# A change to a kernel

A Trainium2 kernel in raw Bass. Each change is traced through the code before it is run; then its result is given, and at the end why.

## The inputs

From the reference program:

~~~python
kernel_name = 'mk_flamingo_gated_d2_seqx_r8_2f1be6'
~~~

The reference program's inputs, by name, type and shape:

~~~text
x: float32 [4, 256, 128]
ctx_1024: float32 [4, 256, 128]
mask_BxS2_bf1: bool [4, 256]
g_xattn: float32 [2]
g_ffn: float32 [2]
L0_xattn_w_igate: float32 [4, 384]
L0_xattn_b_igate: float32 [4]
L0_xattn_w_fgate: float32 [4, 384]
L0_xattn_b_fgate: float32 [4]
L0_xattn_ln_weight: float32 [128]
L0_ffn_Wq: float32 [128, 2560]
L0_ffn_Wkv: float32 [128, 5120]
L0_ffn_Ws: float32 [128, 40]
L0_ffn_Wd: float32 [128, 40]
L0_ffn_Wo: float32 [64, 640]
L1_xattn_gm: float32 [128]
L1_xattn_bm: float32 [128]
L1_xattn_gl: float32 [128]
L1_xattn_bl: float32 [128]
L1_xattn_Wq: float32 [128, 1024]
L1_xattn_Wk: float32 [128, 1024]
L1_xattn_Wv: float32 [128, 1024]
L1_xattn_Wo: float32 [1024, 128]
L1_ffn_gate_w: float32 [128, 8]
L1_ffn_w1: float32 [8, 128, 512]
L1_ffn_b1: float32 [8, 512]
L1_ffn_w2: float32 [8, 512, 128]
L1_ffn_b2: float32 [8, 128]
~~~

## The kernel

This version passes the check below. Parts that the changes do not touch are left out, as marked.

~~~python
from contextlib import ExitStack
import concourse.bass as bass
from concourse import mybir
ALU = mybir.AluOpType
ACT = mybir.ActivationFunctionType
AX = mybir.AxisListType
F32 = mybir.dt.float32
F16 = mybir.dt.float16
BF16 = mybir.dt.bfloat16
U8 = mybir.dt.uint8
U32 = mybir.dt.uint32
P = 128
B, S, D = 4, 256, 128
I = S // P
# ... lines 15 to 27 left out
H2, DH2 = 16, 64
KT = 2 * S // P
HP2 = H2 // 2
INNER = H2 * DH2
# ... lines 32 to 34 left out
N_STAGE = 3
# ... lines 36 to 41 left out
        self.eng, self.sem, self.base, self.k, self.turn, self.per = eng, sem, 0, 0, 0, 0
    def loop(self, turn, per):
        self.base, self.k, self.turn, self.per = self.base + self.k, 0, turn, per
    def end_loop(self, turns):
        assert self.k == self.per, (self.k, self.per)
        self.base, self.k, self.turn, self.per = self.base + turns * self.per, 0, 0, 0
# ... lines 48 to 72 left out
def build(nc, x, ctx_in, mask, g_x, g_f, w_i, b_i, w_f, b_f, ln_w, Wq0, Wkv0, Ws, Wd, Wo0,
          gm, bm, gl, bl, Wq1, Wk1, Wv1, Wo1, gate_w, w1, b1, w2, b2, out):
    with ExitStack() as stack:
# ... lines 76 to 78 left out
        def share(arena, words, *parts):
            area = stack.enter_context(nc.sbuf_tensor(arena, [P, words], F32))
            views = []
            for at, shape, dt in parts:
# ... lines 83 to 86 left out
                assert at + used <= words, arena
                v = area[:, at:at + used]
# ... lines 89 to 98 left out
        banks = stack.enter_context(nc.psum_tensor("banks", [P, 8, 512], F32))
# ... lines 100 to 103 left out
        m.identb = sb("identb", [P, P], BF16)
        m.causal = sb("causal", [P, W0], BF16)
        m.onesb = sb("onesb", [P, P], BF16)
# ... lines 107 to 141 left out
        NV = KT * H2 * (DH2 + 1) // 2
        HALVES_AT = I * M_ROWS + 5 * W0
        m.prod, m.acc, m.v2h, m.v2l, m.ao, m.hTh, m.hTl, m.hf, *work_early = share("work", 16 * HD1,
              (0, (2, E1, HD1), F32), (2 * E1 * HD1, (3, I, HD1), F32),
              (0, (KT, H2, DH2 + 1), F16), (NV, (KT, H2, DH2 + 1), F16), (2 * NV, (I, INNER), F32),
# ... lines 147 to 165 left out
        m.ig, m.fg, m.tmp_a, m.tmp_b, m.logf, m.Ft, m.at, m.mlog, m.en = (
            sb(n, [P, I, B, NH0]) for n in ("ig", "fg", "tmp_a", "tmp_b", "logf", "Ft", "at", "mlog", "en"))
# ... lines 168 to 175 left out
        m.hh = sb("hh", [P, I * NH0, DH0])
# ... lines 177 to 193 left out
        m.den = sb("den", [P, 8])
# ... lines 195 to 202 left out
        m.diag = sb("diag", [P, 2, 512], BF16)
        m.nmax = sb("nmax", [P, 2, I, 2])
# ... lines 205 to 316 left out
        s.c_D_ready = sem("c_D_ready")
# ... lines 318 to 376 left out
        def wide(a, n):
            return a.unsqueeze(2).to_broadcast([P, a.shape[1], n])
        def pe_b(pe, turn, between):
# ... lines 380 to 400 left out
            def scores(b, h):
# ... lines 402 to 405 left out
                r = slice(DH1 * (h % 2), DH1 * (h % 2) + DH1)
# ... lines 407 to 515 left out
        def act_b(act):
            act.sem_inc(s.exp_done, RING)
            def high_qk(b, k):
                act.wait_ge(s.T_ready, b * T1 + (k + 1))
                dst = (m.qTh, m.kTh)[k // I][:, :, (k % I) * P:(k % I + 1) * P]
                act.activation(dst, bank_T[k % 2][:, :].rearrange("p (h c) -> p h c", h=4), ACT.Copy,
# ... lines 522 to 582 left out
        def latent_norm(dve, batches, k):
# ... lines 584 to 587 left out
            for t in range(len(tiles)):
                ins = dve.tensor_scalar(m.ct[:, tiles[t], :], src[:, tiles[t], :], m.mv[:, t, 0:1], m.rs[:, t:t + 1], ALU.subtract, ALU.mult)
# ... lines 590 to 593 left out
        def latent_low(dve, b, bank):
            lat = m.ct[:, b * I:(b + 1) * I, :].rearrange("p i c -> p (i c)")
            dve.tensor_scalar(lat, bank[:, 0:S], m.cols[:, 2:3], m.cols[:, 3:4], ALU.mult, ALU.add).then_inc(s.lat_ready, 1)
            dve.wait_ge(s.lat_hi, b + 1)
            dve.tensor_tensor(m.kvTl[:, b, S:2 * S], lat, m.kvTh[:, b, S:2 * S], ALU.subtract).then_inc(s.lat_lo, 1)
        def dve_b(dve, ch, stats, between):
# ... lines 600 to 603 left out
            def gate_products(b, c, group):
# ... lines 605 to 611 left out
                dve.tensor_tensor(heads8(m.prod[:, k, e, :]), heads8(bank_pj[c % 2][:, :]), wide(g, DH1), ALU.mult).then_inc(s.prod_ready, 1)
# ... lines 613 to 615 left out
            def split_qk(b, k):
                dve.wait_ge(s.T_hi, b * T1 + (k + 1))
                hi, lo = ((m.qTh, m.qTl), (m.kTh, m.kTl))[k // I]
                r = slice((k % I) * P, (k % I + 1) * P)
                turned = bank_T[k % 2][:, :].rearrange("p (h c) -> p h c", h=4)
                if k < I:
                    ins = dve.scalar_tensor_tensor(lo[:, :, r], turned, DH1 ** -0.5, hi[:, :, r], ALU.mult, ALU.subtract)
# ... lines 623 to 629 left out
            def step(b, h, more):
# ... lines 631 to 644 left out
                if h >= 5 and h % 2 == 1:
                    o = (h - 5) // 2
                    dve.wait_ge(s.O_ready, b * H1 + (2 * o + 2 + RING))
                    O = bank_O[o % 2][:, 0:4 * (DH1 + 1)].rearrange("p (h i c) -> p h i c", h=2, i=I)
                    den = m.den[:, 4 * (o % 2):4 * (o % 2) + 4]
                    ch.link(dve.reciprocal(den.rearrange("p (h i) -> p h i", h=2), O[:, :, :, DH1]))
                    dst = m.ho[:, :, 2 * o * DH1:(2 * o + 2) * DH1].rearrange("p i (h c) -> p h i c", h=2)
                    for hh in range(2):
                        ins = dve.tensor_tensor(dst[:, hh, :, :], O[:, hh, :, 0:DH1], wide(den[:, 2 * hh:2 * hh + 2], DH1), ALU.mult)
# ... lines 654 to 659 left out
            def copies_z(b, i, z_group):
# ... lines 661 to 664 left out
                for e in range(E1):
                    ins = dve.tensor_tensor(heads8(m.prod[:, i, e, :]), heads8(m.ho[:, i, :]), wide(md[:, :, e], DH1), ALU.mult)
                ins.then_inc(s.z_ready, 1)
            def add_x2(b, i):
                dve.wait_ge(s.wo_ready, b * I + (i + 1 + 1))
                xi = m.xt[:, b * I + i, :]
                dve.scalar_tensor_tensor(xi, bank_pj[i][:, 3 * P:3 * P + D], m.gf[:, 0:1], xi, ALU.mult, ALU.add).then_inc(s.x2_ready, 1)
# ... lines 672 to 775 left out
        def c_jobs(t):
# ... lines 777 to 779 left out
            jobs = {}
            if n % 2 == 0 and later:
                jobs["c"] = ("q", nb, nn)
            elif n in (1, 3) and b >= 1:
                jobs["c"] = ("ao", b - 1, n // 2, 1)
            elif t == 3:
                jobs["c"] = ("lat", B - 1)
            elif n in (5, 7):
                jobs["c"] = ("ao", b, n // 2 - 2, 0)
            if later:
                jobs["f"] = ("k", nb, nn)
            if n == 0:
                jobs["h"] = ("v", b, KT - 1, 0)
            elif n <= KT:
                jobs["h"] = ("v", b, n - 1, 1)
            elif b + 1 < B:
                jobs["h"] = ("v", b + 1, n - KT - 1, 0)
            if t == STEPS_C - 1:
                jobs["f"], jobs["h"] = ("norm", 0), ("norm", 1)
            return jobs
# ... lines 800 to 806 left out
        for place, j in ordered:
            hi_no[place] = sum(1 for p in job_no if dict(ordered)[p][0] not in ("ao", "lat"))
            job_no[place] = len(job_no)
            if j[0] == "k":
                k_no[j[1] * HP2 + j[2]] = job_no[place]
            if j[0] == "v":
                v_no[j[1] * 2 + j[3]] = job_no[place]
# ... lines 814 to 816 left out
        N_JOBS = len(job_no)
        PAIRS, EXPS = 2 * HP2, 3 * HP2
        def three(pe, o, ah, al, bh, bl):
            pe.matmul(o, ah, bh, start=True, stop=False)
            pe.matmul(o, ah, bl, start=False, stop=False)
            return pe.matmul(o, al, bh, start=False, stop=True)
        def pe_c(pe, turn):
            pe.wait_ge(s.T_free, B * T1 + RING)
            pe.wait_ge(s.O_free, B * O1 + RING)
            pe.wait_ge(s.x2_ready, I + B * I)
            pe.wait_ge(s.lat_lo, B - 1)
            for n in range(N_W0, N_W1):
                pe.wait_ge(s.w_split, n + 1)
            pe.wait_ge(s.kv_free, 2)
            def job(it, place, j):
                n = job_no[place]
                if n >= 2:
                    pe.wait_ge(s.c_pj_free, it * PJ + (n - 1))
                bank, kind = bank_pj2[n % 2], j[0]
                if kind == "v":
                    _, b, a, half = j
                    r, w = slice(a * P, (a + 1) * P), slice(half * 512, (half + 1) * 512)
                    ins = three(pe, bank[:, :], m.kvTh[:, it + b, r], m.kvTl[:, it + b, r], m.wv1h[:, w], m.wv1l[:, w])
                elif kind == "k":
                    _, b, hp = j
                    w = slice(hp * P, (hp + 1) * P)
                    ins = three(pe, bank[:, :], m.wk1h[:, w], m.wk1l[:, w], m.kvTh[:, it + b, :], m.kvTl[:, it + b, :])
                elif kind == "q":
                    _, b, hp = j
                    lat = slice(S, 2 * S)
                    for k in range(2):
                        w = slice((hp + k) * P, (hp + k + 1) * P)
                        ins = three(pe, bank[:, k * S:(k + 1) * S], m.wq1h[:, w], m.wq1l[:, w],
                                    m.kvTh[:, it + b, lat], m.kvTl[:, it + b, lat])
                elif kind == "ao":
                    _, b, i, half = j
                    pe.wait_ge(s.c_O_free, it * HP2 + (b * HP2 + 4 * half + 4))
                    for c in range(4):
                        at = (4 * half + c) * P
                        ins = turn(bank[:, c * P:(c + 1) * P], m.ao[:, i, at:at + P])
                elif kind == "lat":
                    pe.wait_ge(s.x2n_ready, 4)
                    for i in range(I):
                        ins = turn(bank[:, i * P:(i + 1) * P], m.ct[:, j[1] * I + i, :])
                else:
                    pe.wait_ge(s.x3n_ready, 1)
                    ins = turn_tiles(bank, NORM_TILES[j[1]])
                ins.then_inc(s.c_pj_ready, 1)
            def turn_tiles(bank, tiles):
                for t in range(*tiles):
                    ins = turn(bank[:, (t - tiles[0]) * P:(t - tiles[0] + 1) * P], m.ct[:, t, :])
                return ins
            def row_max(it, p, i):
                if i == 0:
                    pe.wait_ge(s.c_pj_free, it * PJ + (k_no[p] + 1))
                    pe.wait_ge(s.maskrow_ready, it + (p // HP2 + 1))
                    if p >= 3:
                        pe.wait_ge(s.c_O_free, it * HP2 + (p - 2))
                    elif p >= 1:
                        pe.wait_ge(s.c_max_done, 2 * p)
                else:
                    pe.wait_ge(s.c_max_done, it * PAIRS + (2 * p + 1))
                for h in range(2):
                    r = slice(DH2 * h, DH2 * h + DH2)
                    pe.matmul(bank_rm[h][:, :], m.q2h[r, p % 4, i * P:(i + 1) * P], m.k2h[r, p % 2, :], start=True, stop=False)
                for h in range(2):
                    r = slice(DH2 * h, DH2 * h + DH2)
                    ins = pe.matmul(bank_rm[h][:, 0:S], m.first_row[r, :], m.maskrow[r, :], start=False, stop=True)
                ins.then_inc(s.c_M_ready, 1)
            def scores_T(it, p, half):
                if p >= 1:
                    pe.wait_ge(s.c_exp_done, it * EXPS + (3 * (p - 1) + 2 + half))
                pair = bank_kq[2 * half:2 * half + 2]
                for k in range(2):
                    kt = 2 * half + k
                    for x in range(3):
                        for h in range(2):
                            r = slice(DH2 * h, DH2 * h + DH2)
                            key = (m.k2h, m.k2l, m.k2h)[x][r, p % 2, kt * P:(kt + 1) * P]
                            q = (m.q2h, m.q2h, m.q2l)[x][r, p % 4, :]
# ... lines 897 to 905 stand in the diff
                if t < STEPS_C - 1:
                    pe.wait_ge(s.c_max_done, it * PAIRS + (2 * t + 4))
                else:
                    pe.wait_ge(s.c_O_free, p)
                if p % 4 == 0:
                    pe.wait_ge(s.c_pj_free, it * PJ + (v_no[p // 4] + 1))
                for u in range(4):
                    o = bank_out[:, u * (DH2 + 1):(u + 1) * (DH2 + 1)]
                    head = 2 * (p % HP2) + u // 2
                    for kt in range(KT):
                        ph, pl = (x[:, p % 2, kt, u * P:(u + 1) * P] for x in (m.Ph, m.Pl))
                        vh, vl = (v[:, kt, head, :] for v in (m.v2h, m.v2l))
                        pe.matmul(o, ph, vh, start=(kt == 0), stop=False)
                        pe.matmul(o, ph, vl, start=False, stop=False)
                        ins = pe.matmul(o, pl, vh, start=False, stop=(kt == KT - 1))
                ins.then_inc(s.c_O_ready, 1)
            def project_ao(it, i, done, bank):
                pe.wait_ge(s.c_pj_free, it * PJ + (done + 1))
                for c in range(HP2):
                    ins = pe.matmul(bank[:, 0:D], m.aoT[:, i, c, :], m.wo1[:, c, :], start=(c == 0), stop=(c == HP2 - 1))
                ins.then_inc(s.c_wo_ready, 1)
            def step(it, t):
                jobs, b, n = c_jobs(t), t // HP2, t % HP2
                scores_T(it, t, 0)
                if t + 1 < STEPS_C:
                    row_max(it, t + 1, 0)
                if "c" in jobs:
                    job(it, (t, "c"), jobs["c"])
# ... lines 934 to 947 stand in the diff
                    row_max(0, 0, 0)
                if p == 2:
                    row_max(0, 0, 1)
            for t in range(SPLIT_AT):
                step(0, t)
            with pe.Fori(0, B - 1) as it:
                for t in range(SPLIT_AT, SPLIT_AT + HP2):
                    step(it, t)
            for t in range(STEPS_C - HP2 + SPLIT_AT, STEPS_C):
                step(0, t)
            values(0, STEPS_C - 1, STEPS_C)
            for p, j in enumerate(AFTER):
                job(0, (STEPS_C, p), j)
            for i in range(I):
                if i == 1:
                    pe.wait_ge(s.c_O_free, STEPS_C)
                project_ao(0, i, job_no[STEPS_C, i], (bank_wo, bank_out)[i])
            hidden(pe, 0, 0)
            pe.wait_ge(s.x3n_ready, 2)
            turn_tiles(bk[4], NEW_TILES).then_inc(s.xdT_ready, 1)
            pe.wait_ge(s.xd_f32, len(NORM_TILES) + 1)
            for t in range(NT):
                ins = pe.matmul(bk[5][:, t * E3:(t + 1) * E3], m.ct[:, t, :], m.gate[:, :], start=True, stop=True)
            ins.then_inc(s.rt_ready, 1)
        def act_c(act):
            act.sem_inc(s.gelu_done, HR)
            act.wait_ge(s.maskb_ready, 1)
            act.wait_ge(s.v2_ones, 1)
            def high_norm(bank, tiles, done):
                w = (tiles[1] - tiles[0]) * P
                act.activation(m.ct[:, slice(*tiles), :].rearrange("p t c -> p (t c)"), bank[:, 0:w], ACT.Copy).then_inc(s.xd_f32, 1)
                act.activation(m.xdTh[:, slice(*tiles), :].rearrange("p t c -> p (t c)"), bank[:, 0:w], ACT.Copy).then_inc(done, 1)
            def high(it, place, j):
                n, kind = job_no[place], j[0]
                if kind == "lat":
                    latent_high(act, j[1])
                if kind in ("ao", "lat"):
                    return
                act.wait_ge(s.c_pj_ready, it * PJ + (n + 1))
                bank = bank_pj2[n % 2]
                if kind == "norm":
                    high_norm(bank, NORM_TILES[j[1]], s.c_pj_hi)
                    return
                if kind == "v":
                    dst, src = m.v2h[:, j[2], j[3] * 8:j[3] * 8 + 8, 0:DH2], heads2(bank[:, :])
                elif kind == "k":
                    dst, src = m.k2h[:, j[2] % 2, :], bank[:, :]
                else:
                    dst, src = m.q2h[:, j[2] % 4:j[2] % 4 + 2, :].rearrange("p n c -> p (n c)"), bank[:, :]
                act.activation(dst, src, ACT.Copy).then_inc(s.c_pj_hi, 1)
            def exps(it, p, r):
                act.wait_ge(s.c_S_ready, it * PAIRS + (2 * p + r // 2 + 1))
                if p >= 1:
                    act.wait_ge(s.c_P_lo, it * EXPS + (3 * (p - 1) + r + 1))
                if r == 0 and p % HP2 == 0:
                    act.wait_ge(s.maskbias_ready, it + (p // HP2 + 1))
                if r < 2:
                    src, bias = banks[:, 2:4, r * S:(r + 1) * S], m.maskbias[:, r:r + 1]
                    hi, full = (a.rearrange("p (h c) -> p h c", h=2) for a in (m.Ph[:, p % 2, r, :], m.Pf[:, r, :]))
                else:
                    src, bias = banks[:, 4:6, :].rearrange("p h (k c) -> p h k c", k=2), 0.0
                    hi, full = (a.rearrange("p k (h c) -> p h k c", h=2) for a in (m.Ph[:, p % 2, 2:4, :], m.Pf[:, 2:4, :]))
                act.activation(full, src, ACT.Exp, scale=DH2 ** -0.5, bias=bias)
                act.activation(hi, src, ACT.Exp, scale=DH2 ** -0.5, bias=bias).then_inc(s.c_exp_done, 1)
            def step(it, t):
                jobs = c_jobs(t)
                exps(it, t, 0)
                if "c" in jobs:
                    high(it, (t, "c"), jobs["c"])
                exps(it, t, 1)
                exps(it, t, 2)
                if t % HP2 == HP2 - 1 and t + 1 < STEPS_C:
                    act.wait_ge(s.c_exp_done, it * EXPS + (3 * t + 2))
                    settle(act, s.settled_act)
                    take_bias(it + (t // HP2 + 1))
                for place in "fh":
                    if place in jobs:
                        high(it, (t, place), jobs[place])
            def take_bias(b):
                act.activation(m.maskbias[:, :], m.maskcol[:, b, :], ACT.Copy).then_inc(s.maskbias_ready, 1)
            take_bias(0)
            for p, j in enumerate(BEFORE):
                high(0, (-1, p), j)
            for t in range(SPLIT_AT):
                step(0, t)
            with act.Fori(0, B - 1) as it:
                for t in range(SPLIT_AT, SPLIT_AT + HP2):
                    step(it, t)
            for t in range(STEPS_C - HP2 + SPLIT_AT, STEPS_C):
                step(0, t)
            for f in range(FT):
                gelu(act, 0, f)
            act.wait_ge(s.xdT_ready, 1)
            high_norm(bk[4], NEW_TILES, s.xd_hi)
            act.wait_ge(s.rt_nmax, 1)
            act.activation(m.ex8[:, :, :], m.lgm[:, :, :], ACT.Exp).then_inc(s.rt_exp, 1)
        def dve_c(dve, ch, stats):
            dve.sem_inc(s.h_lo, HR)
            dve.wait_ge(s.maskb_ready, 1)
            dve.wait_ge(s.v2_ones, 1)
            dve.wait_ge(s.tanh_ready, 1)
            def low_norm(bank, tiles):
                w = (tiles[1] - tiles[0]) * P
                return dve.tensor_tensor(m.xdTl[:, slice(*tiles), :].rearrange("p t c -> p (t c)"), bank[:, 0:w],
                                         m.xdTh[:, slice(*tiles), :].rearrange("p t c -> p (t c)"), ALU.subtract)
            def norm_stats(tiles):
                stats(lambda t: m.xt[:, tiles[0] + t, :], tiles[1] - tiles[0], m.st, m.mv, s.x3_var)
            def norm(k, tiles):
                dve.wait_ge(s.x3_var, k)
                dve.wait_ge(s.x3_rstd, k)
                for t in range(*tiles):
                    c = t - tiles[0]
                    ins = dve.tensor_scalar(m.ct[:, t, :], m.xt[:, t, :], m.mv[:, c, 0:1], m.rs[:, c:c + 1], ALU.subtract, ALU.mult)
                ins.then_inc(s.x3n_ready, 1)
            def low(it, place, j):
                n, kind = job_no[place], j[0]
                bank = bank_pj2[n % 2]
                if kind in ("ao", "lat"):
                    dve.wait_ge(s.c_pj_ready, it * PJ + (n + 1))
                else:
                    dve.wait_ge(s.c_pj_hi, it * PJ_HI + (hi_no[place] + 1))
                if kind == "ao":
                    ins = dve.tensor_copy(m.aoT[:, j[2], 4 * j[3]:4 * j[3] + 4, :].rearrange("p n c -> p (n c)"), bank[:, :])
                elif kind == "lat":
                    latent_low(dve, j[1], bank)
                    dve.wait_ge(s.lat_lo, j[1] + 1)
                    dve.sem_inc(s.c_pj_free, 1)
                    return
                elif kind == "norm":
                    ins = low_norm(bank, NORM_TILES[j[1]])
                elif kind == "v":
                    v = (slice(None), j[2], slice(j[3] * 8, j[3] * 8 + 8), slice(0, DH2))
                    ins = dve.tensor_tensor(m.v2l[v], heads2(bank[:, :]), m.v2h[v], ALU.subtract)
                elif kind == "k":
                    ins = dve.tensor_tensor(m.k2l[:, j[2] % 2, :], bank[:, :], m.k2h[:, j[2] % 2, :], ALU.subtract)
                else:
                    hi, lo = (a[:, j[2] % 4:j[2] % 4 + 2, :].rearrange("p n c -> p (n c)") for a in (m.q2h, m.q2l))
                    ins = dve.tensor_tensor(lo, bank[:, :], hi, ALU.subtract)
                ins.then_inc(s.c_pj_free, 1)
            def take_max(it, p, i):
                dve.wait_ge(s.c_M_ready, it * PAIRS + (2 * p + i + 1))
# ... lines 1089 to 1098 stand in the diff
                dve.wait_ge(s.c_wo_ready, it * I + (b * I + i + 1))
                xi = m.xt[:, it * I + (b * I + i), :]
                return dve.scalar_tensor_tensor(xi, bank[:, 0:D], m.gx[:, 1:2], xi, ALU.mult, ALU.add)
            def take_out(it, p):
                dve.wait_ge(s.c_O_ready, it * HP2 + (p + 1))
                O = bank_out[:, 0:4 * (DH2 + 1)].rearrange("p (h i c) -> p h i c", h=2, i=I)
                den = m.den[:, 4 * (p % 2):4 * (p % 2) + 4]
# ... lines 1106 to 1114 stand in the diff
                if more:
                    take_max(it, t + 1, 0)
                    spread_max(it, t + 1, 0)
                if "c" in jobs:
                    low(it, (t, "c"), jobs["c"])
                if more:
                    take_max(it, t + 1, 1)
                    if n == HP2 - 2 and t + 2 < STEPS_C:
# ... lines 1123 to 1136 stand in the diff
                    take_mask(0)
                if p == 1:
                    take_max(0, 0, 0)
                    spread_max(0, 0, 0)
                if p == 2:
                    take_max(0, 0, 1)
                    spread_max(0, 0, 1)
            for t in range(SPLIT_AT):
                step(0, t)
                if t < 3:
                    if t > 0:
                        latent_norm(dve, [B - 1], 1 + t)
                    if t < 2:
                        latent_stats(dve, stats, [B - 1], 2 + t)
            with dve.Fori(0, B - 1) as it:
                ch.loop(it, HP2)
                for t in range(SPLIT_AT, SPLIT_AT + HP2):
                    step(it, t)
            ch.end_loop(B - 1)
            for t in range(STEPS_C - HP2 + SPLIT_AT, STEPS_C):
                if t == STEPS_C - 1:
                    norm(1, OLD_TILES)
                step(0, t)
                if t == STEPS_C - 3:
                    dve.wait_ge(s.c_O_free, t)
                    norm_stats(OLD_TILES)
            take_out(0, STEPS_C - 1).then_inc(s.c_O_free, 1)
            for p, j in enumerate(AFTER):
                low(0, (STEPS_C, p), j)
            for i in range(I):
                ins = add_x3(0, B - 1, i, (bank_wo, bank_out)[i])
            ch.link(ins)
            norm_stats(NEW_TILES)
            norm(2, NEW_TILES)
            dve.wait_ge(s.xd_hi, 1)
            low_norm(bk[4], NEW_TILES).then_inc(s.xd_lo, 1)
            hidden_low(dve, 0, 0)
            dve.wait_ge(s.rt_ready, 1)
            ch.link(dve.tensor_copy(m.lg[:, :, :].rearrange("p t e -> p (t e)"), bk[5][:, 0:NT * E3]))
            for t in range(NT):
                ins = dve.max(m.m8[:, t, :], m.lg[:, t, :])
            ch.link(ins)
            dve.tensor_tensor(m.lgm[:, :, :], m.lg[:, :, :], m.m8[:, :, 0:1].to_broadcast([P, NT, E3]), ALU.subtract).then_inc(s.rt_nmax, 1)
            for t in range(NT):
                ins = dve.max_index(m.ix8[:, t, :], m.m8[:, t, :], m.lg[:, t, :])
            ch.link(ins)
            ch.link(dve.tensor_copy(m.ixf[:, :], m.ix8[:, :, 0]))
            ch.link(dve.tensor_tensor(m.we1[:, :, :], m.iota_f[:, :].unsqueeze(1).to_broadcast([P, NT, E3]), wide(m.ixf[:, :], E3), ALU.is_equal))
            dve.wait_ge(s.rt_exp, 1)
            ch.link(dve.tensor_reduce(m.sum8[:, :], m.ex8[:, :, :], AX.X, ALU.add))
            ch.link(dve.reciprocal(m.wmax[:, :], m.sum8[:, :]))
            ch.link(dve.tensor_scalar(m.wmax[:, :], m.wmax[:, :], m.gf[:, 1:2], None, ALU.mult))
            dve.tensor_tensor(m.we[:, :, :].rearrange("p e t -> p t e"), m.we1[:, :, :], wide(m.wmax[:, :], E3), ALU.mult).then_inc(s.we_ready, 1)
            dve.wait_ge(s.we_ready, 1)
        def pool_c(pool, ch, rstd, split, latent_rstd):
            pool.wait_ge(s.z_last, 1)
            pool.memset(m.v2h[:, :, :, DH2], 1.0)
            pool.memset(m.v2l[:, :, :, DH2], 0.0).then_inc(s.v2_ones, 1)
            for n in range(N_W1 + N_EARLY, N_WALL):
                split(n)
            def low_exps(it, p):
                for r in range(3):
                    kts = slice(r, r + 1) if r < 2 else slice(2, 4)
                    pool.wait_ge(s.c_exp_done, it * EXPS + (3 * p + r + 1))
                    pool.tensor_tensor(m.Pl[:, p % 2, kts, :], m.Pf[:, kts, :], m.Ph[:, p % 2, kts, :], ALU.subtract).then_inc(s.c_P_lo, 1)
            for t in range(SPLIT_AT):
                low_exps(0, t)
                if t < 2:
                    latent_rstd(2 + t)
            with pool.Fori(0, B - 1) as it:
                for t in range(SPLIT_AT, SPLIT_AT + HP2):
                    low_exps(it, t)
            for t in range(STEPS_C - HP2 + SPLIT_AT, STEPS_C):
                low_exps(0, t)
                if t == STEPS_C - 3:
                    rstd(1, m.mv[:, 0:NT - I, 1], m.rs[:, 0:NT - I], s.x3_var, s.x3_rstd)
            rstd(2, m.mv[:, 0:I, 1], m.rs[:, 0:I], s.x3_var, s.x3_rstd)
        YR = 4
        HR = 4
        bank_h, bank_y = bk[0:HR], bk[4:8]
        HU = 2 * FT
        def hidden(pe, e, a):
# ... lines 1219 to 1222 left out
            for f in range(FT):
                use = a * FT + f
                pe.wait_ge(s.gelu_done, e * HU + (use + 1))
                o, w = bank_h[use % HR][:, :], slice(f * P, (f + 1) * P)
# ... lines 1227 to 1240 left out
        def pe_d(pe, turn):
            pe.sem_inc(s.y_ready, NT)
            pe.wait_ge(s.xd_lo, 1)
            def outputs(e, a, late=0):
                for t in range(HALF):
# ... lines 1246 to 1248 left out
                    for f in range(FT):
                        if t == 0:
                            pe.wait_ge(s.h_lo, e * HU + (a * FT + f + 1 + HR))
                        hh, hl = (h_[:, a, f, t * P:(t + 1) * P] for h_ in (m.hTh, m.hTl))
                        pe.matmul(o, hh, m.w2h[:, e, f, :], start=(f == 0), stop=False)
                        pe.matmul(o, hh, m.w2l[:, e, f, :], start=False, stop=False)
# ... lines 1255 to 1285 left out
        def pool_d(pool):
            pool.wait_ge(s.c_O_ready, STEPS_C)
            with pool.Fori(0, E3) as e:
                for use in range(HU):
# ... lines 1290 to 1293 left out
                    pool.tensor_scalar(m.hTh[:, use // FT, use % FT, :], m.hf[:, use % HR, :], 1.0, 0.0, ALU.mult, ALU.add).then_inc(s.h_hi, 1)
        def dve_d(dve, ch):
            dve.sem_inc(s.y_free, YR)
            def add(e, a, late=0):
                for t in range(a * HALF, (a + 1) * HALF):
                    dve.wait_ge(s.y_ready, e * NT + (NT + t + late + 1))
                    dve.scalar_tensor_tensor(m.xt[:, t, :], bank_y[t % YR][:, 0:D], m.we[:, e, t:t + 1], m.xt[:, t, :], ALU.mult, ALU.add)\
# ... lines 1301 to 1321 left out
        def _(sp):
            sp.dma_start(m.xt[:, :, :], xf).then_inc(s.x_in, 16)
            sp.dma_start(m.ct[:, :, :], cf).then_inc(s.ctx_in, 16)
            for dst, src in ((m.wi_row, w_i), (m.wf_row, w_f)):
                sp.dma_start(dst[:, :], src).then_inc(s.wg_in, 16)
# ... lines 1327 to 1331 left out
            for dst, src in SMALL:
                sp.dma_start(dst, src).then_inc(s.small_in, 16)
# ... lines 1334 to 1345 left out
            for n, (src, w, _, _) in enumerate(chunks):
# ... lines 1347 to 1350 left out
                dst = m.stage[:, n % N_STAGE, 0:w]
                if len(src.shape) == 3:
                    dst = dst.rearrange("p (e n) -> p e n", e=src.shape[1])
                sp.dma_start(dst, src).then_inc(stage_in[n % N_STAGE], 16)
# ... lines 1355 to 1359 left out
        def _(act):
# ... lines 1361 to 1385 left out
            def decay(u):
# ... lines 1387 to 1390 left out
                act.activation(m.Dm[:, u % 2, 0:S], bk[u % 2][:, 0:S], ACT.Exp, scale=-1.0, bias=m.at[:, 0, b, h:h + 1])
                act.activation(m.Dm[:, u % 2, S:W0], bk[u % 2][:, S:W0], ACT.Exp, scale=-1.0, bias=m.at[:, 1, b, h:h + 1]).then_inc(s.D_ready, 1)
# ... lines 1393 to 1429 left out
        def _(pool):
# ... lines 1431 to 1435 left out
            pool.memset(m.identb[:, :], 0.0)
# ... lines 1437 to 1441 left out
            def rstd(k, src, dst, ready, done, n=None):
                pool.wait_ge(ready, k)
                settle(pool, s.settled_pool)
                ch.link(pool.tensor_scalar(dst, src, 1.0, EPS, ALU.mult, ALU.add))
                pool.tensor_tensor(dst, dst, m.mhalf[:, 0:dst.shape[1]], ALU.pow).then_inc(done, 1)
# ... lines 1447 to 1449 left out
            pool.affine_select(out=m.identb[:, :], in_=m.identb[:, :], compare_op=ALU.not_equal, fill=1.0, base=0,
# ... lines 1451 to 1463 left out
            pool.tensor_scalar(m.vx[:, :, :, 0:DH0], m.ct[:, :, :].rearrange("p t (h c) -> p t h c", h=NH0), 1.0, 0.0,
                               ALU.mult, ALU.add).then_inc(s.vx_ready, 1)
            def split(n):
# ... lines 1467 to 1469 left out
                if n >= N_W0:
                    pool.tensor_scalar(hi, raw, 1.0, 0.0, ALU.mult, ALU.add).then_inc(s.w_hi, 1)
                pool.wait_ge(s.w_hi, n + 1)
                pool.tensor_tensor(lo, raw, hi, ALU.subtract).then_inc(s.w_split, 1)
            for j in range(2):
# ... lines 1475 to 1477 left out
                ch.link(pool.tensor_scalar(hi, src, 1.0, 0.0, ALU.mult, ALU.add))
# ... lines 1479 to 1486 left out
            pool.memset(m.onesb[:, :], 1.0)
            ch.link(pool.memset(m.first_row[:, :], 0.0))
            for h in range(2):
                ch.link(pool.memset(m.first_row[DH2 * h:DH2 * h + 1, :], 1.0))
            pool.wait_ge(s.small2_in, 16 * N_SMALL2)
            pool.tensor_scalar(m.maskb[:, :, :], m.mask_u8[:, :, :], BIG, -BIG, ALU.mult, ALU.add)
            pool.tensor_scalar(m.maskcol[:, :, :], m.mask_col8[:, :, :], BIG, -BIG, ALU.mult, ALU.add).then_inc(s.maskb_ready, 1)
# ... lines 1494 to 1502 left out
        def _(pe):
            def turn(dst, src):
                return pe.transpose(dst, src, m.ident[0:src.shape[0], 0:src.shape[0]])
# ... lines 1506 to 1554 left out
            def scores(u):
# ... lines 1556 to 1559 left out
                pe.matmul(L, m.sel3[:, u:u + 1].to_broadcast([M_ROWS, P]), m.M3[:, :], start=True, stop=False)
                for c in (0, S):
                    ins = pe.matmul(L[:, c:c + P], m.identb[:, :], m.causal[:, c:c + P], start=False, stop=(c == S))
# ... lines 1563 to 1565 left out
                r = slice(DH0 * h, DH0 * (h + 1))
                Sb = bk[2 + u % 2]
                for i, at, w in ((0, 0, S), (1, S, P)):
                    qh, ql = (q[r, I * b + i:I * b + I, :].rearrange("p i c -> p (i c)") for q in (m.xTh, m.xTl))
                    kh, kl = (k[r, I * b + i, :] for k in (m.cTh, m.cTl))
                    pe.matmul(Sb[:, at:at + w], kh, qh, start=True, stop=False)
                    pe.matmul(Sb[:, at:at + w], kh, ql, start=False, stop=False)
                    ins = pe.matmul(Sb[:, at:at + w], kl, qh, start=False, stop=True)
                ins.then_inc(s.S0_ready, 1)
            def values(u):
# ... lines 1576 to 1580 left out
                O = bk[4 + b % 2][:, 0:264].rearrange("p (i h c) -> p i h c", i=I, h=NH0)
                pe.matmul(O[:, 0, h, :], C[:, 0:P], m.vx[:, I * b, h, :], start=True, stop=True)
                pe.matmul(O[:, 1, h, :], C[:, P:S], m.vx[:, I * b, h, :], start=True, stop=False)
                ins = pe.matmul(O[:, 1, h, :], C[:, S:W0], m.vx[:, I * b + 1, h, :], start=False, stop=True)
# ... lines 1585 to 1622 left out
        def _(dve):
# ... lines 1624 to 1640 left out
            for t in range(NT):
                dve.tensor_scalar(m.xn[:, t, :], m.xt[:, t, :], m.mv[:, t, 0:1], m.rs[:, t:t + 1], ALU.subtract, ALU.mult).then_inc(s.xn_ready, 1)
# ... lines 1643 to 1647 left out
            for t in range(NT):
                ins = dve.tensor_scalar(m.xn[:, t, :], m.ct[:, t, :], m.mv2[:, t, 0:1], m.rs2[:, t:t + 1], ALU.subtract, ALU.mult)
            ins.then_inc(s.xn_ready, 1)
            dve.wait_ge(s.tanh_ready, 1)
            dve.tensor_scalar(m.lnw[:, :], m.lnw[:, :], 1.0, m.gx[:, 0:1], ALU.add, ALU.mult)
# ... lines 1653 to 1656 left out
            def bias(a):
                return a[:, :].unsqueeze(1).unsqueeze(1).to_broadcast([P, B, I, NH0])
# ... lines 1659 to 1672 left out
            ch.link(dve.tensor_tensor(flat(m.at), flat(m.ig), flat(m.Ft), ALU.subtract))
            for part in range(3):
                ins = dve.tensor_copy(m.a3[:, :, PART_AT * part:PART_AT * part + UNITS], m.at[:, :, :, :].rearrange("p i b h -> p i (b h)"))
# ... lines 1676 to 1687 left out
            for part in range(3):
                r = slice(PART_AT * part, PART_AT * part + UNITS)
# ... lines 1690 to 1693 left out
            def weigh(u):
# ... lines 1695 to 1698 left out
                dve.scalar_tensor_tensor(m.C[:, u % 2, :], bk[2 + u % 2][:, 0:W0], DH0 ** -0.5, m.Dm[:, u % 2, :],
                                         ALU.mult, ALU.mult).then_inc(s.C_ready, 1)
            def finish1(b):
                O = bk[4 + b % 2][:, 0:264].rearrange("p (n c) -> p n c", c=DH0 + 1)
# ... lines 1703 to 1708 left out
                ins = dve.tensor_tensor(m.hh[:, :, :], O[:, :, 0:DH0], wide(m.rn[:, :], DH0), ALU.mult)
                ins.then_inc(s.O0_free, 1)
                dve.wait_ge(s.O0_free, b + 1)
                ch.link(dve.tensor_reduce(m.s32[:, :], m.hh[:, :, :], AX.X, ALU.add))
                ch.link(dve.scalar_tensor_tensor(m.hc[:, :, :], wide(m.s32[:, :], DH0), -1.0 / DH0, m.hh[:, :, :], ALU.mult, ALU.add))
            def variance(b):
                ch.link(dve.tensor_tensor(m.sq[:, :, :], m.hc[:, :, :], m.hc[:, :, :], ALU.mult))
                ch.link(dve.tensor_reduce(m.s32[:, :], m.sq[:, :, :], AX.X, ALU.add))
                dve.tensor_scalar(m.v32[:, :], m.s32[:, :], 1.0 / DH0, None, ALU.mult).then_inc(s.var0, 1)
            def finish2(b):
                dve.wait_ge(s.rstd0, b + 1)
                ch.link(dve.tensor_tensor(m.sq[:, :, :], m.hc[:, :, :], wide(m.r32[:, :], DH0), ALU.mult))
                y = m.sq[:, :, :].rearrange("p (i h) c -> p i (h c)", i=I)
                ch.link(dve.tensor_tensor(y, y, m.lnw[:, :].unsqueeze(1).to_broadcast([P, I, D]), ALU.mult))
# ... lines 1723 to 1725 left out
            def finish3(b):
# ... lines 1727 to 1730 left out
                for i in range(I):
                    ins = dve.tensor_scalar(m.n2[:, i, :], m.xt[:, I * b + i, :], m.mv[:, i, 0:1], m.rs[:, i:i + 1], ALU.subtract, ALU.mult)
# ... lines 1733 to 1742 left out
            def compare(b):
# ... lines 1744 to 1747 left out
                for e in range(E1):
                    if e > 0:
                        ins = dve.tensor_tensor(m.cmp[:, :, e, 0:e], sg[:, :, 0:e], sg[:, :, e:e + 1].to_broadcast([P, N, e]), ALU.is_ge)
                    if e < E1 - 1:
                        ins = dve.tensor_tensor(m.cmp[:, :, e, e:E1 - 1], sg[:, :, e + 1:E1], sg[:, :, e:e + 1].to_broadcast([P, N, E1 - 1 - e]), ALU.is_gt)
                ch.link(ins)
            def top3(b):
                sgf = m.sg[:, :, :].rearrange("p i g -> p (i g)")
                ch.link(dve.tensor_reduce(m.cnt[:, :], m.cmp[:, :, :, :].rearrange("p n e c -> p (n e) c"), AX.X, ALU.add))
                g = slice(I * b, I * b + I)
                dve.tensor_scalar(m.topm[:, g, :].rearrange("p i g -> p (i g)"), m.cnt[:, :], TOP - 0.5, None, ALU.is_lt)
                dve.scalar_tensor_tensor(m.gatev[:, g, :].rearrange("p i g -> p (i g)"), m.cnt[:, :], TOP - 0.5, sgf,
                                         ALU.is_lt, ALU.mult).then_inc(s.gate_ready, 1)
# ... lines 1761 to 1803 left out
~~~

## The check

Each version is built for the chip and then run in the instruction-level simulator with its race detector on. The run must end, and the outputs must be finite and agree with the reference within bounds. A version can fail by a data race, a semaphore race, a deadlock, NaN or inf, wrong values, a read of memory that it has not written, or a refusal by the build. The simulator fills memory that was never written with NaN and refuses most reads of bytes that still belong to an earlier tile.

## Change 1, to the kernel above

~~~diff
--- before.py
+++ after.py
@@ -897,9 +897,13 @@
                             pe.matmul(pair[h][:, k * S:(k + 1) * S], key, q, start=(k == 0 and x == 0), stop=False)
                 if half == 0:
                     pe.wait_ge(s.c_D_ready, it * PAIRS + (2 * p + 2))
-                for h in range(2):
-                    less = m.diag[:, p % 2, h * S:(h + 1) * S].unsqueeze(1).to_broadcast([P, 2, S])
-                    ins = pe.matmul(pair[h][:, :].rearrange("p (k c) -> p k c", k=2), m.onesb[:, :], less, start=False, stop=True)
+                for x in range(2):
+                    for h in range(2):
+                        g = (x + h) % 2
+                        r = slice(DH2 * g, DH2 * g + DH2)
+                        less = m.diag[r, p % 2, h * S:(h + 1) * S].rearrange("p (i c) -> p i c", i=I)[:, :, r]
+                        o = pair[h][:, :].rearrange("p (k i c) -> p k i c", k=2, i=I)[:, :, :, r]
+                        ins = pe.matmul(o, m.onesb[r, :], less.unsqueeze(1).to_broadcast([DH2, 2, I, DH2]), start=False, stop=(x == 1))
                 ins.then_inc(s.c_S_ready, 1)
             def values(it, p, t):
                 pe.wait_ge(s.c_P_lo, it * EXPS + (3 * p + 3))
@@ -934,14 +938,13 @@
                 scores_T(it, t, 1)
                 if t + 1 < STEPS_C:
                     row_max(it, t + 1, 1)
-                if "f" in jobs:
-                    job(it, (t, "f"), jobs["f"])
+                for place in "fh":
+                    if place in jobs:
+                        job(it, (t, place), jobs[place])
                 if t >= 1:
                     values(it, t - 1, t)
                 if b >= 1 and n in (2, 4):
                     project_ao(it, n // 2 - 1, job_no[t - 1, "c"], bank_wo)
-                if "h" in jobs:
-                    job(it, (t, "h"), jobs["h"])
             for p, j in enumerate(BEFORE):
                 job(0, (-1, p), j)
                 if p == 1:
@@ -1089,10 +1092,9 @@
                 dve.tensor_reduce(m.nmax[:, p % 2, i, :], banks[:, 6:8, :], AX.X, ALU.max, negate=True).then_inc(s.c_max_done, 1)
             def spread_max(it, p, i):
                 dve.wait_ge(s.c_max_done, it * PAIRS + (2 * p + i + 1))
-                for h in range(2):
-                    at = (h * I + i) * P
-                    ins = dve.tensor_scalar(m.diag[:, p % 2, at:at + P], m.identb[:, :], m.nmax[:, p % 2, i, h:h + 1], None, ALU.mult)
-                ins.then_inc(s.c_D_ready, 1)
+                dst = m.diag[:, p % 2, :].rearrange("p (h i c) -> p h i c", h=2, i=I)[:, :, i, :]
+                dve.tensor_tensor(dst, m.identb[:, :].unsqueeze(1).to_broadcast([P, 2, P]), wide(m.nmax[:, p % 2, i, :], P), ALU.mult)\
+                    .then_inc(s.c_D_ready, 1)
             def take_mask(b):
                 dve.tensor_copy(m.maskrow[:, :], m.maskb[:, b, :]).then_inc(s.maskrow_ready, 1)
             def add_x3(it, b, i, bank):
@@ -1106,9 +1108,7 @@
                 ch.link(dve.reciprocal(den.rearrange("p (h i) -> p h i", h=2), O[:, :, :, DH2]))
                 at = p % HP2 * P
                 dst = m.ao[:, :, at:at + P].rearrange("p i (h c) -> p h i c", h=2)
-                for hh in range(2):
-                    ins = dve.tensor_tensor(dst[:, hh, :, :], O[:, hh, :, 0:DH2], wide(den[:, 2 * hh:2 * hh + 2], DH2), ALU.mult)
-                return ins
+                return dve.tensor_tensor(dst, O[:, :, :, 0:DH2], den.rearrange("p (h i) -> p h i", h=2).unsqueeze(3).to_broadcast([P, 2, I, DH2]), ALU.mult)
             def step(it, t):
                 jobs, b, n = c_jobs(t), t // HP2, t % HP2
                 more = t + 1 < STEPS_C
@@ -1123,14 +1123,15 @@
                         dve.wait_ge(s.c_max_done, it * PAIRS + (2 * t + 4))
                         take_mask(it + (b + 1))
                     spread_max(it, t + 1, 1)
+                if "f" in jobs:
+                    low(it, (t, "f"), jobs["f"])
                 if t >= 1:
                     ins = take_out(it, t - 1)
                     if b >= 1 and n in (2, 4):
                         ins = add_x3(it, b - 1, n // 2 - 1, bank_wo)
                     ins.then_inc(s.c_O_free, 1)
-                for place in "fh":
-                    if place in jobs:
-                        low(it, (t, place), jobs[place])
+                if "h" in jobs:
+                    low(it, (t, "h"), jobs["h"])
             for p, j in enumerate(BEFORE):
                 low(0, (-1, p), j)
                 if p == 0:
~~~

### Trace

1. Hunks in order.
 - scores_T: two full-height ones-matmuls become four 64-row ones. They read `m.onesb[r, :]` and `m.diag[r, ...]`, write `pair[h]` (banks 2-3 or 4-5), and inc `c_S_ready`.
 - PE step: job "h" moves ahead of `values(t-1)` and `project_ao`. It touches `bank_pj2` and `c_pj_ready`.
 - spread_max: two tensor_scalar become one tensor_tensor into `m.diag`, inc `c_D_ready`.
 - take_out: two tensor_tensor become one into `m.ao`.
 - DVE step: `low` of "f" moves ahead of `take_out`; "h" stays after it.

2. Arithmetic of the four matmuls. Row p of diag holds, for each (h, i), `identb * nmax`, so only column c = p is non-zero. For g = 0, r = 0:64: columns c in 0:64 get the sum over rows 0:64, and rows 64:128 hold zeros there, so nothing is lost. g = 1 is symmetric. `g = (x + h) % 2` gives h=0: g=0,1 and h=1: g=1,0, so each bank gets both column halves once.
 Shapes: `less` is [64, 2, 64], broadcast to [64, 2, 2, 64]. `o` is [128, 2, 2, 64] with steps 256, 128, 1. Each streams 256 elements, under the 512 limit. `m.onesb[r, :]` is [64, 128]. Both inputs start at the same partition, 0 or 64, as in `m.k2h[r, ...]`.

3. Do the accumulate bits hold? `start=(k == 0 and x == 0)` clears the whole bank and writes columns 0:256; the k=1 matmul overwrites 256:512 with bits clear, then sets them. The new matmuls use `start=False` onto set bits, so they add. `stop` now lands on only half of each bank's columns; the Trainium skill says the last flag has no observable effect on trn2. The row_max group likewise stops only on `bank_rm[h][:, 0:S]` while take_max reads all 512 columns.

4. Do two row tiles meet in one bank? The skill's PSUM page warns that writes from different row tiles to one bank at the same time collide. Half 0 order: score matmuls pair rows 0:64 with bank 2 and rows 64:128 with bank 3. The new four are M1 (rows 0, bank 2), M2 (rows 64, bank 3), M3 (rows 64, bank 2), M4 (rows 0, bank 3). M1 and M2 can overlap, on different banks. M3 needs the row group M2 occupies, so it starts after M2 has streamed; M1 started before M2 with equal length, and matmuls start and end in program order. M4 starts no earlier than M3, hence after M2. The rotation `(x + h) % 2` keeps neighbours apart. Afterwards comes row_max on banks 6-7, or "c", "f" or "h" jobs on `bank_pj2`. The semaphore rides on M4, the last to complete.

5. PE move: does "h" overwrite what `values(t-1)` reads? ACT `high` writes `m.v2h` after only `c_pj_ready`, which formerly implied values(t-1) was finished. That implication is gone, so the heads are checked.
 - n=0: job ("v", b, 3, 0) writes heads 0-7; values(t-1) has p%8=7, heads 14-15. Disjoint. The last reader of heads 0-7 was p%8=3, at step n=4.
 - n=1: ("v", b, 0, 1) writes heads 8-15; values has p%8=0, heads 0-1. The last reader of heads 8-15, p%8=7, ran in step n=0, before this job on PE.
 - n=4: ("v", b, 3, 1), heads 8-15; values p%8=3 reads heads 6-7. Disjoint.
 - n=5: ("v", b+1, 0, 0), heads 0-7; values p%8=4 reads heads 8-9. The p%8=3 reader sits in step n=4, already ahead of this job.
 - n=7: tile 2 of heads 0-7; values p%8=6 reads heads 12-13.
 No overlap, and in-order matmul completion makes `c_pj_ready` cover earlier steps' readers.

6. Are the new values complete in time? values at p%4==0 waits `c_pj_free` for `v_no[p // 4] + 1`. The last half-0 job is in step n=0, first read in step n=1; the last half-1 job is in n=4, first read in n=5. DVE frees both a step earlier.

7. Last step, t=31: "f" is norm 0 and "h" norm 1; both wait `x3n_ready` 1, given by `norm(1, OLD_TILES)` before DVE step 31. The buffers behind `m.xdTh` are in left-out lines; values(31) follows both norm jobs in either version, so v2h and v2l still had to survive them. Overlap with the P slot of p=30 cannot be seen.

8. Deadlock? PE step t: job h number n waits `c_pj_free >= n-1`, that is job n-2: "c" of this step, or "h" of the previous step where no "c" exists. DVE frees "c" before take_out, and the previous "h" a step earlier. DVE low f waits `c_pj_hi`, from ACT high f, after exps(t, 2); those need scores_T(t, 1), which PE issued earlier, and `c_P_lo` of t-1. None needs values(t-1). Then take_out waits `c_O_ready >= t`, from values(t-1), which waits `c_max_done` 2t+4 from take_max(t+1, 1), ahead of low f on DVE. No cycle. ACT and DVE count order stays c, f, h, matching job_no, so `c_pj_free` and `c_pj_hi` keep their meaning.

9. Bank reuse. values(t-1) still follows take_max(t+1, 1); row_max(t+2, 0) still waits `c_O_free >= t`. add_x3 needs project_ao, which stays after values and waits a job of step t-1. These are untouched by moving "h" ahead.

10. spread_max operands: `dst` is [P, 2, 128] with h step 256; identb broadcasts to [P, 2, 128]; `wide(m.nmax[:, p % 2, i, :], P)` takes [P, 2] to [P, 2, 128]. Column h gets nmax[..., i, h], as before. Both inputs are in SBUF from partition 0. The wait on `c_max_done` stays ahead, and `c_D_ready` still rises once per call. Diag slot p%2 was last read by scores of p-2, issued before the row_max that take_max(p, i) awaits.

11. take_out: dst, O and den are all [P, 2, 2, 64], three free dims each. The skill names the tensor_tensor layout as three 3-D patterns, with partitions carried apart, so it fits. den index 2h+i matches the `(h i)` view. Only O is in PSUM. There is still one `ch.link` per call, so `assert self.k == self.per` holds at HP2.

12. Weighing: the riskiest access is ACT's v2h write no longer behind values(t-1); the head split `jobs["h"] = ("v", b, n - 1, 1)` against `head = 2 * (p % HP2) + u // 2` closes it. Second is row tiles in one bank, closed by `g = (x + h) % 2`. A hidden alias or a build limit on 3-dim patterns remains. The forecast is a pass.

Verdict before the run: it passes the check (chance of passing: 82 in 100).

### Result

The version failed with a data race.

~~~text
PsumBankConflict: PSUM bank conflict (core 0): PE WRITE(banks) and the earlier PE WRITE(banks) both use PSUM bank 2, partitions 0-31, and nothing orders them: the earlier instruction is PE instruction #1486 and engine PE is only synchronized with PE instructions through #1467. PSUM collision: two Tensor Engine matmuls from different row tiles (stationary operands at SBUF partitions 0 and 64, tiling mode 64x128) write the same PSUM bank quadrant (partitions 0-127 and 0-127) without ordering. The PE array runs different row tiles of one tiling mode concurrently; on trn2 this is NRT error 1004 (PSUM_COLLISION) at 4 or more fp32 columns per matmul and silently wrong sums at 1-2 columns.
Prior Instruction I-3073 :  PE Matmult wait:S[s_c_D_ready]>=2 out=[dt.float32@banks_set+1024:[[4096, 128], [128, 4], [1, 64]]] in=[dt.bfloat16@diag_set:[[1024, 64], [0, 2], [128, 2], [1, 64]], dt.bfloat16@onesb_set:[[128, 64], [1, 128]]] start_tensor_calc=False stop_tensor_calc=False tile_size=(64, 128) tile_position=(0, 0) 
Current Instruction I-3075 :  PE Matmult out=[dt.float32@banks_set+1088:[[4096, 128], [128, 4], [1, 64]]] in=[dt.bfloat16@diag_set+65600:[[1024, 64], [0, 2], [128, 2], [1, 64]], dt.bfloat16@onesb_set+8192:[[128, 64], [1, 128]]] start_tensor_calc=False stop_tensor_calc=True tile_size=(64, 128) tile_position=(64, 0) 
~~~

## Trying a fix

The message names two PE writes to bank 2. The earlier is the x=0, h=0 matmul, rows 0:64, columns from 1024; the current is x=1, h=0, rows 64:128, columns from 1088, stop True. Both are 64x128 tiles. The change's `g = (x + h) % 2` sends both row tiles into each `pair[h]`, and no wait stands between them; PE is synchronized only through #1467, not #1486. Start and end in program order, step 4's argument, does not forbid overlap across row tiles. x=1, h=1 repeats this in the odd bank, and half 1 in banks 4-5. The old full-height matmuls had no such pair. A completion wait must separate x=0 from x=1. Placed there, it also covers the score matmuls and leaves each x pair on different banks.

~~~diff
--- before.py
+++ after.py
@@ -316,4 +316,5 @@
         s.c_max_done = sem("c_max_done")
         s.c_D_ready = sem("c_D_ready")
+        s.c_less_half = sem("c_less_half")
         s.c_P_lo = sem("c_P_lo")
         s.c_exp_done = sem("c_exp_done")
@@ -899,4 +900,7 @@
                     pe.wait_ge(s.c_D_ready, it * PAIRS + (2 * p + 2))
                 for x in range(2):
+                    if x == 1:
+                        ins.then_inc(s.c_less_half, 1)
+                        pe.wait_ge(s.c_less_half, it * PAIRS + (2 * p + half + 1))
                     for h in range(2):
                         g = (x + h) % 2
~~~

The last x=0 matmul raises the new semaphore, and PE waits before either x=1 matmul, ordering all earlier row-tile writes. Each call adds one, so the count is 2p + half + 1, with PAIRS per loop turn, matching `c_S_ready`. PE supplies its own increment first, so no deadlock follows. The remaining risks are the left-out semaphore helper and total, and a second fault in the moved jobs, whose printed orderings hold. Chance of passing: 85 in 100.

The patched version passed the check.

The run confirms that a PE completion wait between x=0 and x=1 clears the message; the patched version was not run on a chip. The patch cures the fault: M1 and M2 finish before M3 and M4. It gives up the overlap of the two x pairs. In the cause, "columns from 1024" is a misreading: 1024 and 1088 are offsets over the eight banks, so columns 0 and 64 of bank 2.

## Why change 1 failed

The deciding rule is in the Trainium skill's PSUM page: different row tiles may not access one bank at the same time, and software must order them. Before the change, the score matmuls kept each row tile on its own bank, and each ones-matmul spanned all 128 rows. No pair of row tiles met there.

On a chip: each matmul writes 256 columns per partition, well above the 4 at which both the page and the message give error 1004. The one matmul between them (x=0, h=1) may delay I-3075 because it holds rows 64:128, but no printed rule makes that an ordering. Harm is likely; not run.

The trace in hindsight. Step 4 went wrong. It cited the rule, then closed it with "M3 needs the row group M2 occupies, so it starts after M2 has streamed; M1 started before M2 with equal length, and matmuls start and end in program order". That is a timing argument. The skill's tensor page says that matmuls of different row tiles run concurrently, starting about 4 ns apart. Streaming order also ignores the drain of M1 into bank 2.

The unchanged code showed the care needed: the score matmuls bind `r` and `pair[h]` to the same `h`, and so does `bank_rm[h]`. The changed loop is where g and h part. Step 12 ranked this second and called `g = (x + h) % 2` its closing line, though that line only sets the order: the split puts both row tiles on each bank whatever the order of g. The remaining hunks, closed in steps 5 to 11, also stand in the patched version, which passed with all of them together.

To carry over. When a matmul is split by contraction rows, list row tile and PSUM bank for every piece: two row tiles of one tiling mode on one bank and quadrant need a semaphore wait or an explicit drain between them, and disjoint columns or an intervening matmul on another bank do not replace it.
